# A change to a kernel

A Trainium2 kernel in raw Bass. Each change is traced through the code before it is run; then its result is given, and at the end why.

## The inputs

From the reference program:

~~~python
kernel_name = 'mk_flamingo_gated_d2_seqx_r8_606c4e'
~~~

The reference program's inputs, by name, type and shape:

~~~text
x: float32 [128, 64, 128]
ctx_1024: float32 [128, 64, 128]
mask_1x1xSxS2_ff0: float32 [1, 1, 64, 64]
mask_BxS2_bk1: bool [128, 64]
g_xattn: float32 [2]
g_ffn: float32 [2]
L0_xattn_Wq: float32 [128, 128]
L0_xattn_bq: float32 [128]
L0_xattn_Wk: float32 [128, 128]
L0_xattn_bk: float32 [128]
L0_xattn_Wv: float32 [128, 128]
L0_xattn_bv: float32 [128]
L0_xattn_Wo: float32 [128, 128]
L0_xattn_bo: float32 [128]
L0_ffn_router_w: float32 [8, 128]
L0_ffn_w_fc: float32 [8, 128, 512]
L0_ffn_b_fc: float32 [8, 512]
L0_ffn_w_proj: float32 [8, 512, 128]
L0_ffn_b_proj: float32 [8, 128]
L1_xattn_Wq: float32 [128, 128]
L1_xattn_bq: float32 [128]
L1_xattn_Wk: float32 [128, 128]
L1_xattn_bk: float32 [128]
L1_xattn_Wv: float32 [128, 128]
L1_xattn_bv: float32 [128]
L1_ffn_W1: float32 [512, 128]
L1_ffn_b1: float32 [512]
L1_ffn_W2: float32 [128, 512]
L1_ffn_b2: float32 [128]
~~~

## The kernel

This version passes the check below. Parts that the changes do not touch are left out, as marked.

~~~python
from contextlib import ExitStack
import concourse.bass as bass
from concourse import mybir
ALU = mybir.AluOpType
ACT = mybir.ActivationFunctionType
AX_X = mybir.AxisListType.X
F32 = mybir.dt.float32
F32R = mybir.dt.float32r
BF16 = mybir.dt.bfloat16
U8 = mybir.dt.uint8
U32 = mybir.dt.uint32
P = 128
BATCH, SEQ, DM = 128, 64, 128
NTOK = BATCH * SEQ
TILES = NTOK // P
QUAD = 4
SUPERS = TILES // QUAD
ST = QUAD * P
# ... lines 19 to 23 left out
LN_EPS = 1e-5
BANDS = 4
def layer0_attention(nc, ctx, d, g, sb, sem):
    x_sb = g["x_sb"]
    ident, tg = g["ident"], g["tanh_gates"]
    wq, wk, wv, wo, bq, bk, bv, bo, mask, ctx_in = (
        g["layer0"][n] for n in ("wq", "wk", "wv", "wo", "bq", "bk", "bv", "bo", "mask", "ctx_in"))
    qk_in, w_in, loaded, x_in = (g["layer0"][n] for n in ("qk_in", "w_in", "loaded", "x_in"))
    scales = g["layer0"]["scales"]
    stats, mean, rstd = g["stats"], g["mean"], g["rstd"]
    xn = sb("a_xn", [P, QUAD, DM], F32)
    xn_t = sb("a_xn_t", [P, ST], F32)
# ... lines 36 to 40 left out
    vals = [sb(f"a_vals{u}", [P, QUAD, 2, VB], F32) for u in range(2)]
    probs = sb("a_probs", [P, 4, HEADS, SEQ], F32)
    top = sb("a_top", [P, 4, HEADS], F32)
    probs_t = sb("a_probs_t", [P, 2, GROUPS, P], F32)
    rsum = sb("a_rsum", [P, HEADS], F32)
# ... lines 46 to 48 left out
    ps_s = ctx.enter_context(nc.psum_tensor("a_ps_s", [P, BANDS, 2, QUAD, SEQ], F32))
    ps_pt = [ctx.enter_context(nc.psum_tensor(f"a_ps_pt{j}", [P, 4, P], F32)) for j in range(2)]
    ps_1 = ctx.enter_context(nc.psum_tensor("a_ps_1", [P, QUAD, P], F32))
    ps_o = ctx.enter_context(nc.psum_tensor("a_ps_o", [P, 512], F32))
    held = sem("a_held")
    consts, own_set, bq_set = sem("a_consts"), sem("a_own_set"), sem("a_bq_set")
    xn_off, xn_ready = sem("a_xn_off"), sem("a_xn_ready")
    bo_added = sem("a_bo_added")
    xt_ps, ct_ps = sem("a_xt_ps"), sem("a_ct_ps")
    xt_sb, ct_sb = sem("a_xt_sb"), sem("a_ct_sb")
    q_ps, k_ps, q_sb, k_sb = sem("a_q_ps"), sem("a_k_ps"), sem("a_q_sb"), sem("a_k_sb")
    v_ps, v_sb = sem("a_v_ps"), sem("a_v_sb")
    s_ps, s_sb = sem("a_s_ps"), sem("a_s_sb")
    top_ready, shifted = sem("a_top_ready"), sem("a_shifted")
    pt_ps, pt_sb = sem("a_pt_ps"), sem("a_pt_sb")
    o_ps, rsum_ready, o_sb = sem("a_o_ps"), sem("a_rsum_ready"), sem("a_o_sb")
    ot_ps, ot_sb = sem("a_ot_ps"), sem("a_ot_sb")
    y_ps, y_sb, x_out, stats_out = (sem(f"a_{n}") for n in ("y_ps", "y_sb", "x_out", "stats_out"))
    ctx_view = d["ctx_1024"].rearrange("(a b) s c -> (b s) a c", b=2)
    def sweep(eng, step, before_first=None):
        for s in range(-1, 2):
            if s == 0 and before_first:
                before_first()
            step(s, s % 2)
        with eng.Fori(0, (SUPERS - 4) // 2) as i:
            step(i * 2 + 2, 0)
            step(i * 2 + 3, 1)
        for s in range(SUPERS - 2, SUPERS + 1):
            step(s, s % 2)
    def hold(eng):
        eng.sem_inc(held, 1)
    block = ctx.enter_context(nc.Block())
    @block.sync
    def _(sp):
        def step(s, u):
            nxt = s + 2
            if there(nxt, SUPERS) and later(nxt, 1):
                sp.wait_ge(loaded, nxt * 16)
                hold(sp)
                if later(nxt, 2):
                    sp.wait_ge(ct_ps, nxt - 1)
                    hold(sp)
                sp.dma_start(ctx_in[:, u], ctx_view[:, bass.ds(nxt * QUAD, QUAD), :]).then_inc(loaded, 16)
        sweep(sp, step)
# ... lines 93 to 188 left out
        def scores(j, u):
            for t in range(2):
                for i in range(BANDS):
                    for b in range(2):
                        at = slice(P * (j + t) + SEQ * b, P * (j + t) + SEQ * b + SEQ)
                        rows = slice(32 * i, 32 * i + 32)
                        mm = pe.matmul(ps_s[SEQ * b:SEQ * b + SEQ, i, t], q_t[rows, u, at], spread[rows, u, :, at],
                                       start=True, stop=True)
            return mm
# ... lines 198 to 283 left out
    def _(dve):
# ... lines 285 to 298 left out
        def step(s, u):
            for j in range(QUAD):
# ... lines 301 to 310 left out
                if there(s, SUPERS) and j == 0:
# ... lines 312 to 317 left out
                    for b in range(2):
                        for r in range(2):
                            src = ps_1[SEQ * b:SEQ * b + SEQ].rearrange("p t (g r e) -> p t g r e", r=2, e=DH)
                            bias = bv[SEQ * b:SEQ * b + SEQ].rearrange("p (g r e) -> p g r e", r=2, e=DH)
                            out = vals[u][SEQ * r:SEQ * r + SEQ, :, b].rearrange("p t (g w) -> p t g w", w=2 * VW)
                            dve.tensor_tensor(out[:, :, :, VW * r:VW * r + DH], src[:, :, :, r],
                                              bias[:, :, r].unsqueeze(1).broadcast_to([SEQ, QUAD, GROUPS, DH]),
                                              ALU.add).then_inc(v_sb, 1)
                if there(t, TILES):
                    dve.wait_ge(s_ps, s * 2 + j // 2 + 1)
                    if later(t, 4):
                        dve.wait_ge(pt_ps, t * 2 - 6)
                    dve.tensor_tensor(probs[:, j].rearrange("p (i k) q -> p i k q", i=BANDS), ps_s[:, :, j % 2],
                                      mask[:].unsqueeze(1).unsqueeze(1).broadcast_to([P, BANDS, QUAD, SEQ]),
                                      ALU.subtract).then_inc(s_sb, 1)
                    dve.wait_ge(s_sb, t + 1)
                    dve.tensor_reduce(top[:, j], probs[:, j], AX_X, ALU.max).then_inc(top_ready, 1)
                if there(t - 4, TILES) and j % 2:
                    dve.wait_ge(x_out, s * 2 + j // 2 - 1)
                    for k in range(2):
                        dve.bn_stats(row(stats, t - 5 + k), row(x_sb, t - 5 + k)).then_inc(stats_out, 1)
        sweep(dve, step, other_scales)
def sweep(eng, step, peeled=2):
    for s in range(-2, peeled):
        step(s, s % 2)
    with eng.Fori(0, (SUPERS - peeled - 2) // 2) as i:
        step(i * 2 + peeled, 0)
        step(i * 2 + peeled + 1, 1)
    for s in range(SUPERS - 2, SUPERS + 2):
        step(s, s % 2)
def there(n, count):
    return not isinstance(n, int) or 0 <= n < count
def later(n, least):
# ... lines 351 to 365 stand in the diff
    probs = sb("c_probs", [P, 2, QUAD, P], F32)
    rsum = sb("c_rsum", [P, 2, QUAD], F32)
    gain = sb("c_gain", [P, 2, QUAD], F32)
# ... lines 369 to 543 stand in the diff
CHUNKS = HID // P
def layer1_ffn(nc, ctx, d, g, sb, sem):
    x_sb, ident, tg = g["x_sb"], g["ident"], g["tanh_gates"]
    mean, rstd = g["mean"], g["rstd"]
    ROOMS = 4
    hid = sb("d_hid", [P, SUPERS, CHUNKS, ST], F32)
    wqt = sb("d_wqt", [P, 2, CHUNKS, P], BF16)
    wscale = g["wscale"]
    b1 = sb("d_b1", [P, CHUNKS], F32)
    b2 = sb("d_b2", [P, DM], F32)
    ext = g["ext"]
    peak = sb("d_peak", [P, 2], F32)
    both = sb("d_both", [2, 1], F32)
# ... lines 557 to 561 left out
    warm = sb("d_warm", [P, 1], F32)
# ... lines 563 to 567 left out
    scales = scale_buffers(sb, sem, "last")
    def qscale(dve, q, amax, namin, step, at):
        def then(ins, wait=True):
# ... lines 571 to 585 left out
    def bank(name):
        return ctx.enter_context(nc.psum_tensor(name, [P, CHUNKS, P], F32))
    ps_x = bank("d_ps_x")
# ... lines 589 to 598 left out
     h_scale, x_less, b2_added, t_ready, c_ready, hq_ready, y_ps, x_out, stored, warmed) = (sem("d_" + n) for n in names)
# ... lines 600 to 603 left out
    block = ctx.enter_context(nc.Block())
    @block.sync
    def _(sp):
        sp.dma_start(wqt[:], g["ffn_weights"]).then_inc(w_in, 16)
        sp.dma_start(b1[:], d["L1_ffn_b1"].rearrange("(a p) -> p a", p=P), allow_slow_non_contiguous=True).then_inc(w_in, 16)
        sp.dma_start(b2[:], d["L1_ffn_b2"].partition_broadcast(P)).then_inc(w_in, 16)
        for s in range(SUPERS):
            sp.wait_ge(x_out, s + 1)
            sp.dma_start(out_view[:, s * QUAD:s * QUAD + QUAD, :], x_sb[:, s * QUAD:s * QUAD + QUAD, :])\
                .then_inc(stored, 16)
        sp.wait_ge(stored, 16 * SUPERS)
    @block.gpsimd
    def _(pool):
        def normalise(n):
            if n >= ROOMS:
                pool.wait_ge(xt_ps, n - ROOMS + 1)
            four = slice(n * QUAD, n * QUAD + QUAD)
            room = xq32[:, n % ROOMS]
            pool.tensor_tensor(room, x_sb[:, four, :], mean[:, four].unsqueeze(2).broadcast_to([P, QUAD, DM]),
                               ALU.subtract).then_inc(x_less, 1)
            pool.wait_ge(x_less, n + 1)
            pool.tensor_tensor(room, room, rstd[:, four].unsqueeze(2).broadcast_to([P, QUAD, DM]),
                               ALU.mult).then_inc(n_ready, 1)
# ... lines 627 to 659 left out
        def evict_x(n):
            act.wait_ge(xt_ps, n + 1)
            if n >= 2:
                act.wait_ge(h_ps, n * 4 - 4)
            act.activation(xqt[:, n % 2], ps_x[:].rearrange("p a b -> p (a b)"), ACT.Identity,
                           bias=qs[0][:, 9:10]).then_inc(xt_sb, 1)
# ... lines 666 to 689 left out
        def transpose_x(n):
            pe.wait_ge(xq_ready, n + 1)
            if n >= 1:
                pe.wait_ge(xt_sb, n)
            for k in range(QUAD):
                mm = pe.transpose(ps_x[:, k], xq32[:, n % ROOMS, k], ident[:])
            mm.then_inc(xt_ps, 1)
# ... lines 697 to 740 left out
        at = qscale(dve, qs[0], peaks[:, 0:1], peaks[:, 1:2], qstep, 0)
# ... lines 742 to 754 left out
        at = qscale(dve, qs[1], hps[:, 0:1], hps[:, 1:2], qstep, at)
# ... lines 756 to 781 left out
EXPERTS = 8
RT = ST
REGION = NTOK + RT
ETILES = (2 * NTOK + EXPERTS * (RT - 1)) // RT
RW = DM + 4
SPARE = ETILES - 2 * NTOK // RT
PADDED = EXPERTS + SPARE
def mixture(nc, ctx, d, g, sb, sem):
    tokens_to = nc.dram_tensor("m_rows", (EXPERTS * REGION + SPARE * RT, RW), F32, kind="Internal").ap()
    results = g["results"] = nc.dram_tensor("m_results", (2 * NTOK + PADDED * RT, DM), F32, kind="Internal").ap()
# ... lines 792 to 795 left out
    g["keys_t"] = nc.dram_tensor("m_keys_t", (P, NTOK), F32, kind="Internal").ap()
    g["values"] = nc.dram_tensor("m_values", (P, TILES, DM), F32, kind="Internal").ap()
# ... lines 798 to 801 left out
def route(nc, ctx, d, g, sem, tokens_to, wall, ball, tables, ends):
    x_sb, ident, tg, mean, rstd = g["x_sb"], g["ident"], g["tanh_gates"], g["mean"], g["rstd"]
    def sb(name, shape, dt):
        return ctx.enter_context(nc.sbuf_tensor(name, shape, dt))
    CT = 2 * QUAD
    NCH = TILES // CT
    rows = sb("r_rows", [P, TILES, 2, RW], F32)
    xn = sb("r_xn", [P, 2, CT, DM], F32)
    xn_t = sb("r_xn_t", [P, 2, QUAD, P], F32)
# ... lines 811 to 815 left out
    logits, work, first, second = (sb(f"r_{n}", TE, F32) for n in ("logits", "work", "first", "second"))
# ... lines 817 to 823 left out
    before = sb("r_before", [P, P], BF16)
# ... lines 825 to 829 left out
    end = sb("r_end", [P, EXPERTS], F32)
# ... lines 831 to 845 left out
    keys_t = sb("r_keys_t", [P, 2, ST], F32)
    values = sb("r_values", [P, 2, QUAD, DM], F32)
    def bank(name, shape, dt=F32):
        return ctx.enter_context(nc.psum_tensor(name, shape, dt))
# ... lines 850 to 852 left out
    ps_w = bank("r_ps_w", [P, 4, P])
    ps_x, ps_k, ps_v0 = (bank(f"r_ps_{n}", [P, QUAD, P]) for n in ("x", "k", "v"))
# ... lines 855 to 864 left out
    def hold(eng):
        eng.sem_inc(held, 1)
# ... lines 867 to 872 left out
        end = eng.value_load(ends[0:1, e:e + 1], min_val=e * REGION, max_val=e * REGION + NTOK)
# ... lines 874 to 1194 left out
def experts(nc, ctx, d, g, sem, tokens_to, results, wall, ball, tables):
    ident = g["ident"]
    def sb(name, shape, dt):
        return ctx.enter_context(nc.sbuf_tensor(name, shape, dt))
    NR = RT // P
    ROWS, SETS = 6, 3
    weights = sb("e_weights", [P, SETS, 4, HID], F32R)
    rows_in = sb("e_rows", [P, ROWS, NR, RW], F32)
    bias = sb("e_bias", [P, ROWS, CHUNKS + 1], F32)
# ... lines 1204 to 1209 left out
    ps_x = ctx.enter_context(nc.psum_tensor("e_ps_x", [P, NR, P], F32))
    ps_h = [ctx.enter_context(nc.psum_tensor(f"e_ps_h{n}", [P, RT], F32)) for n in range(CHUNKS)]
    ps_y = [ctx.enter_context(nc.psum_tensor(f"e_ps_y{n}", [P, RT], F32)) for n in range(2)]
    ps_r = ctx.enter_context(nc.psum_tensor("e_ps_r", [P, NR, P], F32))
    names = ("xt_ps", "xt_hi", "xt_lo", "h_ps", "h_sb", "h_hi", "h_lo", "h_used", "yt_sb", "yr_ps", "to_ready", "y_sb")
    (xt_ps, xt_hi, xt_lo, h_ps, h_sb, h_hi, h_lo, h_used, yt_sb, yr_ps, to_ready, y_sb) = (sem("e_" + n) for n in names)
    r_in, b_in = ([sem(f"e_{n}_in{k}") for k in range(ROWS)] for n in "rb")
    w_in = [sem(f"e_w_in{k}") for k in range(SETS)]
    sent = [sem(f"e_sent{v}") for v in range(2)]
    with nc.Block() as block:
# ... lines 1220 to 1291 left out
        def _(pe):
            for t in range(-2, ETILES + 1):
# ... lines 1294 to 1315 left out
                for c in range(CHUNKS):
# ... lines 1317 to 1320 left out
                    if c == 0:
# ... lines 1322 to 1328 left out
                        if there(last, ETILES):
# ... lines 1330 to 1332 left out
                            for r in range(NR):
                                mm = pe.transpose(ps_r[:, r], yt[:, P * r:P * r + P], ident[:])
                            mm.then_inc(yr_ps, 1)
        @block.vector
        def _(dve):
            for t in range(-2, ETILES):
# ... lines 1339 to 1347 left out
                if there(n, ETILES):
                    split(0)
                if there(m, ETILES):
                    dve.wait_ge(xt_hi, m + 1)
                    if m >= 2:
                        dve.wait_ge(h_ps, m * 4 - 4)
                    dve.tensor_tensor(xt[:, m % 2, 1], ps_x[:].rearrange("p r t -> p (r t)"),
                                      xt[:, m % 2, 0].bitcast(F32), ALU.subtract).then_inc(xt_lo, 1)
                if there(n, ETILES):
# ... lines 1357 to 1493 stand in the diff
    x_sb, stats, ident, tg = g["x_sb"], g["stats"], g["ident"], g["tanh_gates"]
    w = g["layer0"] = {n: sb(f"a_{n}", [P, DM], F32) for n in ("wq", "wk", "wv", "wo", "bv", "bo")}
    w.update({n: sb(f"a_{n}", [P, 1], F32) for n in ("bq", "bk")})
    w["mask"] = sb("a_mask", [P, SEQ], F32)
    w["ctx_in"] = sb("a_ctx_in", [P, 2, QUAD, DM], F32)
    w.update({n: sem(f"a_{n}") for n in ("qk_in", "w_in", "loaded")})
    x_in = w["x_in"] = [sem(f"x_in{n}") for n in range(len(X_LOADS))]
    scales = w["scales"] = scale_buffers(sb, sem, "first")
    gates_in, ident_step, gates_ready = sem("gates_in"), sem("ident_step"), sem("gates_ready")
    x_view = d["x"].rearrange("(a b) s c -> (b s) a c", b=2)
    ctx_view = d["ctx_1024"].rearrange("(a b) s c -> (b s) a c", b=2)
    block = ctx.enter_context(nc.Block())
    @block.sync
    def _(sp):
        def load_x(n):
            first, end = X_LOADS[n]
            sp.dma_start(x_sb[:, first:end, :], x_view[:, first:end, :]).then_inc(x_in[n], 16)
        for n in range(FIRST // QUAD):
# ... lines 1512 to 1519 left out
        for n in "vo":
            sp.dma_start(w["w" + n][:], d["L0_xattn_W" + n]).then_inc(w["w_in"], 16)
# ... lines 1522 to 1528 left out
    def _(pool):
        pool.memset(ident[:], 0.0).then_inc(ident_step, 1)
        pool.wait_ge(ident_step, 1)
        pool.affine_select(out=ident[:], in_=ident[:], compare_op=ALU.not_equal, fill=1.0, base=0,
                           pattern=[[-1, P]], channel_multiplier=1).then_inc(ident_step, 1)
    @block.scalar
    def _(act):
        scales_on_act(act, scales, 0)
        act.wait_ge(gates_in, 32)
        act.activation(tg[:], tg[:], ACT.Tanh).then_inc(gates_ready, 1)
    @block.vector
    def _(dve):
        for n in range(FIRST // QUAD):
            dve.wait_ge(x_in[n], 16)
            for t in range(*X_LOADS[n]):
                dve.bn_stats(stats[:, t], x_sb[:, t]).then_inc(scales["stats_out"], 1)
        scales_on_dve(dve, g, scales, 0, slice(0, FIRST))
def scale_buffers(sb, sem, name):
    room = {n: sb(f"ln_{n}_{name}", [P, TILES], F32) for n in ("diff", "var")}
    room.update({n: sem(f"ln_{n}_{name}") for n in ("stats_out", "step", "var_ready", "std_ready", "done")})
    return room
def scales_on_dve(dve, g, room, nth, tiles):
    stats, mean, rstd = (g[n][:, tiles] for n in ("stats", "mean", "rstd"))
    diff, var = room["diff"][:, tiles], room["var"][:, tiles]
    step = room["step"]
    if nth or tiles.stop < TILES:
        dve.wait_ge(room["stats_out"], tiles.stop)
# ... lines 1556 to 1563 left out
    dve.tensor_scalar(var, var, 1.0 / DM, LN_EPS, ALU.mult, ALU.add).then_inc(step, 1)
    dve.wait_ge(step, nth * 6 + 6)
    dve.scalar_tensor_tensor(out=var, in0=diff, scalar=0.25, in1=var,
                             op0=ALU.mult, op1=ALU.add).then_inc(room["var_ready"], 1)
    dve.wait_ge(room["std_ready"], nth + 1)
    dve.reciprocal(rstd, var).then_inc(room["done"], 1)
def scales_on_act(act, room, nth, tiles=None):
    tiles = tiles or (slice(0, FIRST), slice(FIRST, TILES))[nth]
    act.wait_ge(room["var_ready"], nth + 1)
    act.activation(room["var"][:, tiles], room["var"][:, tiles], ACT.Sqrt).then_inc(room["std_ready"], 1)
def layernorm_scales(nc, ctx, d, g, sb, sem):
    g["uid"] = g["uid"] + 1
    room = scale_buffers(sb, sem, g["uid"])
    every = slice(0, TILES)
    block = ctx.enter_context(nc.Block())
    @block.vector
    def _(dve):
        scales_on_dve(dve, g, room, 0, every)
    @block.scalar
    def _(act):
        scales_on_act(act, room, 0, every)
def store_x(nc, ctx, d, g, sb, sem):
    stored = sem("stored")
    block = ctx.enter_context(nc.Block())
    @block.sync
    def _(sp):
# ... lines 1590 to 1596 stand in the diff
            "x_sb": whole.enter_context(nc.sbuf_tensor("x_sb", [P, TILES, DM], F32)),
            "stats": whole.enter_context(nc.sbuf_tensor("stats", [P, TILES, 6], F32)),
            "mean": whole.enter_context(nc.sbuf_tensor("mean", [P, TILES], F32)),
            "rstd": whole.enter_context(nc.sbuf_tensor("rstd", [P, TILES], F32)),
            "ext": whole.enter_context(nc.sbuf_tensor("ext", [P, 2, TILES], F32)),
            "wscale": whole.enter_context(nc.sbuf_tensor("wscale", [P, 2], F32)),
            "uid": 0,
            "ident": whole.enter_context(nc.sbuf_tensor("ident", [P, P], F32)),
            "tanh_gates": whole.enter_context(nc.sbuf_tensor("tanh_gates", [P, 4], F32)),
        }
        for group in stages or STAGES:
            with ExitStack() as shared:
                def sb(name, shape, dt):
                    return shared.enter_context(nc.sbuf_tensor(name, shape, dt))
                def sem(name):
                    group_sems.append(nc.alloc_semaphore(name=name))
                    return group_sems[-1]
                group_sems = []
                for stage in group:
                    with ExitStack() as ctx:
                        stage(nc, ctx, d, g, sb, sem)
# ... lines 1618 to 1639 left out
~~~

## The check

Each version is built for the chip and then run in the instruction-level simulator with its race detector on. The run must end, and the outputs must be finite and agree with the reference within bounds. A version can fail by a data race, a semaphore race, a deadlock, NaN or inf, wrong values, a read of memory that it has not written, or a refusal by the build. The simulator fills memory that was never written with NaN and refuses most reads of bytes that still belong to an earlier tile. The race detector takes semaphore waits and drains, with what follows from them, as order. Queue order serves between TensorE's matmuls and transposes, except in the row-tile case below; on another engine it does not order a compute instruction's write after an earlier compute instruction's read, whatever the distance. It also counts as data races, when nothing orders them, two engines on one PSUM bank and 32-partition quadrant, reads included; two matmuls from different row tiles of one tiling mode into one bank and quadrant; and two Pool instructions in which different Q7 cores both read or both write the same 16 partitions, the cores being counted from each operand's start partition. A wait on an engine's compute instruction covers its earlier compute instructions. Most reads of SBUF or PSUM bytes last written under another tensor's name are refused, padding included.

## Change 1, to the kernel above

~~~diff
--- before.py
+++ after.py
@@ -351,15 +351,28 @@
     return not isinstance(n, int) or n >= least
 def row(x, tile):
     return x[:, bass.ds(tile, 1), :].rearrange("p a c -> p (a c)")
+BATCHES = ((0, 1), (1, 2), (2, 3), (3, 7), (7, 11), (11, 16))
+SUMS_ON_DVE = 5
+TWO_LOADS = ((0, 1), (1, 2), (2, 3), (3, 5), (5, 7), (7, 10), (10, 13), (13, 16))
 def layer1_attention(nc, ctx, d, g, sb, sem):
     x_sb, ident, tg = g["x_sb"], g["ident"], g["tanh_gates"]
-    stats, mean, rstd = g["stats"], g["mean"], g["rstd"]
-    scales = g["gather"]["scales"]
-    early = g["layer1"]
-    wq, bq, mask_u8, keys_t, vals = (early[n] for n in ("wq", "bq", "mask_u8", "keys_t", "vals"))
-    w_in, m_in, k_in, v_in = (early[n] for n in ("w_in", "m_in", "k_in", "v_in"))
-    term_k, term_q, terms = (early[n] for n in ("term_k", "term_q", "terms"))
-    xn = sb("c_xn", [P, QUAD, DM], F32)
+    rstd, wscale, ext = g["rstd"], g["wscale"], g["ext"]
+    two = sb("c_two", [P, SUPERS, QUAD, 2, DM], F32)
+    w = sb("c_w", [P, 2, CHUNKS, P], F32)
+    wqt = sb("c_wqt", [P, 2, CHUNKS, P], BF16)
+    wpeak = sb("c_wpeak", [P, 2], F32)
+    wboth = sb("c_wboth", [2, 1], F32)
+    winv = sb("c_winv", [P, 2], F32)
+    magic = sb("c_magic", [P, 2], F32)
+    eps = sb("c_eps", [P, 1], F32)
+    warm = sb("c_warm", [P, 1], F32)
+    wq, bq = sb("c_wq", [P, DM], F32), sb("c_bq", [P, 1], F32)
+    keys_t, vals = sb("c_keys_t", [P, 2, ST], F32), sb("c_vals", [P, 2, QUAD, DM], F32)
+    term_k, term_q = sb("c_term_k", [65, 2, QUAD, 2, SEQ], BF16), sb("c_term_q", [65, P], BF16)
+    rows_in = sb("c_rows_in", [P, TILES, 6], F32)
+    mv = sb("c_mv", [P, TILES, 2], F32)
+    std = sb("c_std", [P, TILES], F32)
+    xn = sb("c_xn", [P, 2, QUAD, DM], F32)
     xn_t = sb("c_xn_t", [P, ST], F32)
     q = sb("c_q", [P, ST], F32)
     ntop = sb("c_ntop", [P, 2, QUAD], F32)
@@ -369,175 +382,312 @@
     probs_t = sb("c_probs_t", [P, QUAD, P], F32)
     def bank(name):
         return ctx.enter_context(nc.psum_tensor(name, [P, QUAD, P], F32))
-    ps_x, ps_q, ps_pt = (bank(f"c_ps_{n}") for n in ("x", "q", "pt"))
+    ps_x, ps_q, ps_pt, ps_w = (bank(f"c_ps_{n}") for n in ("x", "q", "pt", "w"))
     ps_s, ps_o = ([bank(f"c_ps_{n}{u}") for u in range(2)] for n in "so")
-    held, mask_ready = (sem(f"c_{n}") for n in ("held", "mask_ready"))
-    x_less, xn_ready, xt_ps, xt_sb = (sem(f"c_{n}") for n in ("x_less", "xn_ready", "xt_ps", "xt_sb"))
-    q_ps, q_sb = (sem(f"c_{n}") for n in ("q_ps", "q_sb"))
-    s_ps, top_step, top_ready, p_ready = (sem(f"c_{n}") for n in ("s_ps", "top_step", "top_ready", "p_ready"))
-    pt_ps, pt_sb, o_ps, gain_step, x_out, stats_out = (
-        sem(f"c_{n}") for n in ("pt_ps", "pt_sb", "o_ps", "gain_step", "x_out", "stats_out"))
-    def hold(eng):
-        eng.sem_inc(held, 1)
+    two_in = [sem(f"c_two_in{n}") for n in range(len(TWO_LOADS))]
+    k_in, m_in, v_in = ([sem(f"c_{n}_in{u}") for u in range(2)] for n in "kmv")
+    names = ("w_in", "q_in", "mask_cast", "consts", "terms", "wpeak_ready", "wrows_ps", "wboth_ready", "wpeaks_ps",
+             "wscaled", "winv_ready", "w_rounded", "w_clamped", "wt_ps", "wt_sb", "wt_out",
+             "dve_summed", "dve_added", "pool_summed", "pool_added", "rows_ready", "mv_ready", "std_ready", "rstd_ready",
+             "x_less", "xn_ready", "xt_ps", "xt_sb", "q_ps", "q_sb", "s_ps", "top_ready", "p_ready",
+             "pt_ps", "pt_sb", "o_ps", "gain_ready", "x_out", "stats_out", "warmed")
+    (w_in, q_in, mask_cast, consts, terms, wpeak_ready, wrows_ps, wboth_ready, wpeaks_ps,
+     wscaled, winv_ready, w_rounded, w_clamped, wt_ps, wt_sb, wt_out,
+     dve_summed, dve_added, pool_summed, pool_added, rows_ready, mv_ready, std_ready, rstd_ready,
+     x_less, xn_ready, xt_ps, xt_sb, q_ps, q_sb, s_ps, top_ready, p_ready,
+     pt_ps, pt_sb, o_ps, gain_ready, x_out, stats_out, warmed) = (sem("c_" + n) for n in names)
+    two_view = g["results"][0:2 * NTOK, :].rearrange("(t p k) c -> p t k c", p=P, k=2)
+    mask_rows = nc.dram_tensor("c_mask_rows", (SUPERS, ST), BF16, kind="Internal").ap()
+    weights_out = g["ffn_weights"] = nc.dram_tensor("c_weights_out", (P, 2, CHUNKS, P), BF16, kind="Internal").ap()
+    load_of = {s: n for n, (first, end) in enumerate(TWO_LOADS) for s in range(first, end)}
+    batch_of = {s: n for n, (first, end) in enumerate(BATCHES) for s in range(first, end)}
+    def tiles(s):
+        return slice(s * QUAD, s * QUAD + QUAD)
     block = ctx.enter_context(nc.Block())
     @block.sync
     def _(sp):
-        def step(s, u):
-            n = s + 2
-            if there(n, SUPERS) and later(n, 1):
-                sp.wait_ge(k_in, n * 16)
-                hold(sp)
-                if later(n, 2):
-                    sp.wait_ge(s_ps, n - 1)
-                    hold(sp)
-                sp.dma_start(keys_t[:, u], g["keys_t"][:, bass.ds(n * ST, ST)]).then_inc(k_in, 16)
-            n = s + 1
-            if there(n, SUPERS) and later(n, 1):
-                sp.wait_ge(v_in, n * 16)
-                hold(sp)
-                if later(n, 2):
-                    sp.wait_ge(o_ps, n - 1)
-                    hold(sp)
-                sp.dma_start(vals[:, 1 - u], g["values"][:, bass.ds(n * QUAD, QUAD), :]).then_inc(v_in, 16)
-        sweep(sp, step)
+        def load_two(n):
+            first, end = TWO_LOADS[n]
+            sp.dma_start(two[:, first:end].rearrange("p s t k c -> p (s t) k c"), two_view[:, QUAD * first:QUAD * end])\
+                .then_inc(two_in[n], 16)
+        def load_keys(n):
+            sp.dma_start(keys_t[:, n % 2], g["keys_t"][:, n * ST:n * ST + ST]).then_inc(k_in[n % 2], 16)
+        def load_mask(n):
+            sp.dma_start(term_k[0:1, n % 2].rearrange("p t b k -> p (t b k)"), mask_rows[n:n + 1, :])\
+                .then_inc(m_in[n % 2], 16)
+        def load_values(n):
+            sp.dma_start(vals[:, n % 2], g["values"][:, n * QUAD:n * QUAD + QUAD, :]).then_inc(v_in[n % 2], 16)
+        load_two(0)
+        sp.dma_start(w[:, 0], d["L1_ffn_W1"].rearrange("(a p) c -> p a c", p=P)).then_inc(w_in, 16)
+        sp.dma_start(w[:, 1], d["L1_ffn_W2"].rearrange("c (a p) -> c a p", p=P)).then_inc(w_in, 16)
+        load_two(1)
+        sp.dma_start(wq[:], d["L1_xattn_Wq"]).then_inc(q_in, 16)
+        sp.dma_start(bq[:], d["L1_xattn_bq"].rearrange("(p a) -> p a", a=1)).then_inc(q_in, 16)
+        load_two(2)
+        load_keys(0)
+        sp.wait_ge(mask_cast, 16)
+        sp.wait_ge(terms, 9)
+        load_mask(0)
+        load_mask(1)
+        load_two(3)
+        load_values(0)
+        load_two(4)
+        load_keys(1)
+        load_values(1)
+        for n in range(5, len(TWO_LOADS)):
+            load_two(n)
+        for n in range(2, SUPERS + 1):
+            if n < SUPERS:
+                sp.wait_ge(s_ps, n - 1)
+                load_keys(n)
+                load_mask(n)
+            if n > 2:
+                sp.wait_ge(o_ps, n - 2)
+                load_values(n - 1)
     @block.gpsimd
     def _(pool):
+        pool.dma_start(mask_rows, d["mask_BxS2_bk1"].rearrange("(s b) k -> s (b k)", s=SUPERS)).then_inc(mask_cast, 16)
+        pool.memset(magic[:, 0:1], MAGIC).then_inc(consts, 1)
+        pool.memset(magic[:, 1:2], -MAGIC).then_inc(consts, 1)
+        pool.memset(eps[:], LN_EPS).then_inc(consts, 1)
+        pool.memset(term_k[:], 0.0).then_inc(terms, 1)
+        pool.memset(term_q[:], 0.0).then_inc(terms, 1)
+        pool.wait_ge(terms, 2)
+        for u in range(2):
+            pool.memset(term_k[32:33, u, :, 1, :], -1e30).then_inc(terms, 1)
+            pool.memset(term_k[64:65, u, :, 0, :], -1e30).then_inc(terms, 1)
+        pool.memset(term_q[0:1, :], 1.0).then_inc(terms, 1)
+        pool.memset(term_q[32:33, 0:SEQ], 1.0).then_inc(terms, 1)
+        pool.memset(term_q[64:65, SEQ:P], 1.0).then_inc(terms, 1)
+        def add_results(n):
+            pool.wait_ge(two_in[load_of[n]], 16)
+            pool.tensor_tensor(two[:, n, :, 0], two[:, n, :, 0], two[:, n, :, 1], ALU.add).then_inc(pool_summed, 1)
+            pool.wait_ge(pool_summed, n - SUMS_ON_DVE + 1)
+            pool.tensor_tensor(x_sb[:, tiles(n)], x_sb[:, tiles(n)], two[:, n, :, 0], ALU.add).then_inc(pool_added, 1)
         def normalise(n):
-            if later(n, 1):
-                pool.wait_ge(xt_ps, n)
-            if isinstance(n, int) and n == FIRST // QUAD:
-                pool.wait_ge(scales["done"], 2)
-            four = bass.ds(n * QUAD, QUAD)
-            pool.tensor_tensor(xn[:], x_sb[:, four, :], mean[:, four].unsqueeze(2).broadcast_to([P, QUAD, DM]),
+            pool.wait_ge(rstd_ready, batch_of[n] + 1)
+            if n >= 2:
+                pool.wait_ge(xt_ps, n - 1)
+            pool.tensor_tensor(xn[:, n % 2], x_sb[:, tiles(n)], mv[:, tiles(n), 0:1].broadcast_to([P, QUAD, DM]),
                                ALU.subtract).then_inc(x_less, 1)
             pool.wait_ge(x_less, n + 1)
-            pool.tensor_tensor(xn[:], xn[:], rstd[:, four].unsqueeze(2).broadcast_to([P, QUAD, DM]),
+            pool.tensor_tensor(xn[:, n % 2], xn[:, n % 2], rstd[:, tiles(n)].unsqueeze(2).broadcast_to([P, QUAD, DM]),
                                ALU.mult).then_inc(xn_ready, 1)
+        pool.wait_ge(terms, 9)
         normalise(0)
-        g["gather"]["other_sums"](pool)
-        pool.wait_ge(m_in, 16)
-        def step(s, u):
-            n = s + 2
-            if there(n, SUPERS):
-                if not isinstance(n, int) or n:
-                    normalise(n)
-                if later(n, 2):
-                    pool.wait_ge(s_ps, n - 1)
-                    hold(pool)
-                pool.tensor_copy(term_k[0:1, u].rearrange("p t b k -> p (t b k)"),
-                                 mask_u8[:, bass.ds(n, 1)].rearrange("p a k -> p (a k)")).then_inc(mask_ready, 1)
-        sweep(pool, step)
+        add_results(5)
+        normalise(1)
+        add_results(6)
+        normalise(2)
+        for n in range(3, SUPERS):
+            if n + 4 < SUPERS:
+                add_results(n + 4)
+            normalise(n)
     @block.scalar
     def _(act):
-        act.wait_ge(w_in, 32)
-        def step(s, u):
-            if there(s - 1, SUPERS):
+        act.activation(warm[:], tg[:, 0:1], ACT.Square).then_inc(warmed, 1)
+        act.wait_ge(warmed, 1)
+        act.activation(warm[:], warm[:], ACT.Sqrt).then_inc(warmed, 1)
+        act.wait_ge(consts, 3)
+        def roots(n):
+            of = slice(BATCHES[n][0] * QUAD, BATCHES[n][1] * QUAD)
+            act.wait_ge(mv_ready, BATCHES[n][1] * QUAD)
+            act.activation(std[:, of], mv[:, of, 1], ACT.Sqrt, bias=eps[:, 0:1]).then_inc(std_ready, 1)
+        def evict_x(n):
+            act.wait_ge(xt_ps, n + 1)
+            if n >= 1:
+                act.wait_ge(q_ps, n)
+            act.activation(xn_t[:], ps_x[:].rearrange("p a b -> p (a b)"), ACT.Copy).then_inc(xt_sb, 1)
+        def evict_q(n):
+            act.wait_ge(q_ps, n + 1)
+            if n >= 1:
+                act.wait_ge(s_ps, n)
+            act.activation(q[:], ps_q[:].rearrange("p a b -> p (a b)"), ACT.Identity, bias=bq[:, 0:1]).then_inc(q_sb, 1)
+        roots(0)
+        evict_x(0)
+        roots(1)
+        act.wait_ge(q_in, 32)
+        evict_q(0)
+        roots(2)
+        act.wait_ge(winv_ready, 1)
+        for n in range(2):
+            act.activation(w[:, n], w[:, n], ACT.Identity, scale=winv[:, n:n + 1], bias=magic[:, 0:1]).then_inc(w_rounded, 1)
+        evict_x(1)
+        for s in range(SUPERS + 1):
+            u = s % 2
+            if s >= 1:
                 act.wait_ge(pt_ps, s)
-                if later(s - 1, 1):
+                if s >= 2:
                     act.wait_ge(o_ps, s - 1)
-                act.activation(probs_t[:], ps_pt[:], ACT.Copy).then_inc(pt_sb, 1)
-            if isinstance(s, int) and s == 0:
-                scales_on_act(act, scales, 1)
-            n = s + 1
-            if there(n, SUPERS):
-                act.wait_ge(q_ps, n + 1)
-                if later(n, 1):
-                    act.wait_ge(s_ps, n)
-                act.activation(q[:], ps_q[:].rearrange("p a b -> p (a b)"), ACT.Identity, bias=bq[:, 0:1]).then_inc(q_sb, 1)
-            if there(s, SUPERS):
+                act.activation(probs_t[:], ps_pt[:], ACT.Identity, scale=tg[:, 1:2]).then_inc(pt_sb, 1)
+            if s + 1 < SUPERS:
+                evict_q(s + 1)
+            if s < SUPERS:
                 act.wait_ge(top_ready, s + 1)
                 for k in range(QUAD):
                     act.activation(probs[:, u, k], ps_s[u][:, k], ACT.Exp, bias=ntop[:, u, k:k + 1],
                                    accum_out=rsum[:, u, k:k + 1]).then_inc(p_ready, 1)
-            n = s + 2
-            if there(n, SUPERS):
-                act.wait_ge(xt_ps, n + 1)
-                if later(n, 1):
-                    act.wait_ge(q_ps, n)
-                act.activation(xn_t[:], ps_x[:].rearrange("p a b -> p (a b)"), ACT.Copy).then_inc(xt_sb, 1)
-        sweep(act, step)
-        act.wait_ge(g["gather"]["wt_out"], 16)
+            if s + 2 < SUPERS:
+                evict_x(s + 2)
+            if s in (0, 4, 8):
+                roots(3 + s // 4)
+            if s == 1:
+                for n in range(2):
+                    act.wait_ge(wt_ps, n + 1)
+                    act.activation(wqt[:, n], ps_w[:], ACT.Identity, bias=magic[:, 1:2]).then_inc(wt_sb, 1)
+                act.wait_ge(wt_sb, 2)
+                act.dma_start(weights_out, wqt[:]).then_inc(wt_out, 16)
+        act.wait_ge(wt_out, 16)
     @block.tensor
     def _(pe):
-        pe.wait_ge(w_in, 32)
-        def step(s, u):
-            if there(s - 1, SUPERS):
+        def transpose_x(n):
+            pe.wait_ge(xn_ready, n + 1)
+            if n >= 1:
+                pe.wait_ge(xt_sb, n)
+            for k in range(QUAD):
+                mm = pe.transpose(ps_x[:, k], xn[:, n % 2, k], ident[:])
+            mm.then_inc(xt_ps, 1)
+        def queries(n):
+            pe.wait_ge(xt_sb, n + 1)
+            if n >= 1:
+                pe.wait_ge(q_sb, n)
+            pe.matmul(ps_q[:].rearrange("p a b -> p (a b)"), wq[:], xn_t[:], start=True, stop=True).then_inc(q_ps, 1)
+        def scores(n):
+            u = n % 2
+            pe.wait_ge(q_sb, n + 1)
+            pe.wait_ge(k_in[u], (n // 2 + 1) * 16)
+            pe.wait_ge(m_in[u], (n // 2 + 1) * 16)
+            if n >= 2:
+                pe.wait_ge(p_ready, n * 4 - 4)
+            for k in range(QUAD):
+                tok = slice(P * k, P * k + P)
+                pe.matmul(ps_s[u][:, k], q[:, tok], keys_t[:, u, tok], start=True, stop=False)
+                mm = pe.matmul(ps_s[u][:, k], term_q[:], term_k[:, u, k].rearrange("p b k -> p (b k)"),
+                               start=False, stop=True)
+            mm.then_inc(s_ps, 1)
+        pe.wait_ge(wpeak_ready, 2)
+        pe.transpose(ps_w[0:2, 0, :], wpeak[:], ident[:]).then_inc(wrows_ps, 1)
+        pe.wait_ge(wboth_ready, 1)
+        pe.transpose(ps_w[:, 1, 0:2], wboth[:].broadcast_to([2, P]), ident[0:2, 0:2]).then_inc(wpeaks_ps, 1)
+        transpose_x(0)
+        pe.wait_ge(q_in, 32)
+        queries(0)
+        pe.wait_ge(terms, 9)
+        scores(0)
+        transpose_x(1)
+        for s in range(SUPERS + 1):
+            u = s % 2
+            if s >= 1:
                 pe.wait_ge(p_ready, s * 4)
-                if later(s - 1, 1):
+                if s >= 2:
                     pe.wait_ge(pt_sb, s - 1)
                 for k in range(QUAD):
                     mm = pe.transpose(ps_pt[:, k], probs[:, 1 - u, k], ident[:])
                 mm.then_inc(pt_ps, 1)
-            n = s + 1
-            if there(n, SUPERS):
-                pe.wait_ge(xt_sb, n + 1)
-                if later(n, 1):
-                    pe.wait_ge(q_sb, n)
-                pe.matmul(ps_q[:].rearrange("p a b -> p (a b)"), wq[:], xn_t[:], start=True, stop=True)\
-                    .then_inc(q_ps, 1)
-            if there(s - 1, SUPERS):
+            if s + 1 < SUPERS:
+                queries(s + 1)
+            if s >= 1:
                 pe.wait_ge(pt_sb, s)
-                pe.wait_ge(v_in, s * 16)
-                if later(s - 1, 2):
+                pe.wait_ge(v_in[1 - u], ((s - 1) // 2 + 1) * 16)
+                if s >= 3:
                     pe.wait_ge(x_out, s * 4 - 8)
                 for k in range(QUAD):
                     mm = pe.matmul(ps_o[1 - u][:, k], probs_t[:, k], vals[:, 1 - u, k], start=True, stop=True)
                 mm.then_inc(o_ps, 1)
-            n = s + 2
-            if there(n, SUPERS):
-                pe.wait_ge(xn_ready, n + 1)
-                if later(n, 1):
-                    pe.wait_ge(xt_sb, n)
-                for k in range(QUAD):
-                    mm = pe.transpose(ps_x[:, k], xn[:, k], ident[:])
-                mm.then_inc(xt_ps, 1)
-            n = s + 1
-            if there(n, SUPERS):
-                pe.wait_ge(q_sb, n + 1)
-                pe.wait_ge(k_in, n * 16 + 16)
-                pe.wait_ge(mask_ready, n + 1)
-                if later(n, 2):
-                    pe.wait_ge(p_ready, n * 4 - 4)
-                for k in range(QUAD):
-                    tok = slice(P * k, P * k + P)
-                    pe.matmul(ps_s[1 - u][:, k], q[:, tok], keys_t[:, 1 - u, tok], start=True, stop=False)
-                    mm = pe.matmul(ps_s[1 - u][:, k], term_q[:],
-                                   term_k[:, 1 - u, k].rearrange("p b k -> p (b k)"),
-                                   start=False, stop=True)
-                mm.then_inc(s_ps, 1)
-        sweep(pe, step, peeled=4)
+            if s + 2 < SUPERS:
+                transpose_x(s + 2)
+            if s + 1 < SUPERS:
+                scores(s + 1)
+            if s == 1:
+                for n in range(2):
+                    pe.wait_ge(w_clamped, n + 1)
+                    if n:
+                        pe.wait_ge(wt_sb, 1)
+                    for c in range(CHUNKS):
+                        mm = pe.transpose(ps_w[:, c], w[:, n, c], ident[:])
+                    mm.then_inc(wt_ps, 1)
     @block.vector
     def _(dve):
-        def step(s, u):
-            if there(s - 1, SUPERS):
+        def add_results(n):
+            dve.wait_ge(two_in[load_of[n]], 16)
+            dve.tensor_tensor(two[:, n, :, 0], two[:, n, :, 0], two[:, n, :, 1], ALU.add).then_inc(dve_summed, 1)
+            dve.wait_ge(dve_summed, n + 1)
+            dve.tensor_tensor(x_sb[:, tiles(n)], x_sb[:, tiles(n)], two[:, n, :, 0], ALU.add).then_inc(dve_added, 1)
+        def rows_of(n):
+            if n < SUMS_ON_DVE:
+                dve.wait_ge(dve_added, n + 1)
+            else:
+                dve.wait_ge(pool_added, n - SUMS_ON_DVE + 1)
+            for t in range(n * QUAD, n * QUAD + QUAD):
+                dve.bn_stats(rows_in[:, t], x_sb[:, t]).then_inc(rows_ready, 1)
+            for t in range(n * QUAD, n * QUAD + QUAD):
+                dve.wait_ge(rows_ready, t + 1)
+                dve.bn_aggr(mv[:, t], rows_in[:, t]).then_inc(mv_ready, 1)
+        def factors(n):
+            of = slice(BATCHES[n][0] * QUAD, BATCHES[n][1] * QUAD)
+            dve.wait_ge(std_ready, n + 1)
+            dve.reciprocal(rstd[:, of], std[:, of]).then_inc(rstd_ready, 1)
+        def step(s, batch=None):
+            u = s % 2
+            if 1 <= s <= SUPERS:
                 dve.wait_ge(p_ready, s * 4)
-                dve.reciprocal(gain[:, 1 - u], rsum[:, 1 - u]).then_inc(gain_step, 1)
-                dve.wait_ge(gain_step, s * 2 - 1)
-                dve.tensor_scalar(gain[:, 1 - u], gain[:, 1 - u], tg[:, 1:2], None, ALU.mult).then_inc(gain_step, 1)
-            if there(s, SUPERS):
+                dve.reciprocal(gain[:, 1 - u], rsum[:, 1 - u]).then_inc(gain_ready, 1)
+            if s < SUPERS:
                 dve.wait_ge(s_ps, s + 1)
-                if later(s, 2):
+                if s >= 2:
                     dve.wait_ge(p_ready, s * 4 - 4)
-                dve.tensor_reduce(ntop[:, u], ps_s[u][:], AX_X, ALU.max).then_inc(top_step, 1)
-                dve.wait_ge(top_step, s + 1)
-                dve.tensor_scalar(ntop[:, u], ntop[:, u], -1.0, None, ALU.mult).then_inc(top_ready, 1)
+                dve.tensor_reduce(ntop[:, u], ps_s[u][:], AX_X, ALU.max, negate=True).then_inc(top_ready, 1)
+            if batch is not None:
+                factors(batch)
             p = s - 2
-            if there(p, SUPERS):
-                dve.wait_ge(gain_step, p * 2 + 2)
+            if p >= 0:
+                dve.wait_ge(gain_ready, p + 1)
                 dve.wait_ge(o_ps, p + 1)
                 for k in range(QUAD):
-                    xs = row(x_sb, p * QUAD + k)
+                    xs = x_sb[:, p * QUAD + k]
                     dve.scalar_tensor_tensor(out=xs, in0=ps_o[u][:, k], scalar=gain[:, u, k:k + 1], in1=xs,
                                              op0=ALU.mult, op1=ALU.add).then_inc(x_out, 1)
                 for k in range(QUAD):
                     dve.wait_ge(x_out, p * 4 + 1 + k)
-                    tile = p * QUAD + k
-                    dve.bn_stats(row(stats, tile), row(x_sb, tile)).then_inc(stats_out, 1)
-                four = bass.ds(p * QUAD, QUAD)
+                    dve.bn_stats(g["stats"][:, p * QUAD + k], x_sb[:, p * QUAD + k]).then_inc(stats_out, 1)
                 for e, op in enumerate((ALU.max, ALU.min)):
-                    dve.tensor_reduce(g["ext"][:, e, four], x_sb[:, four, :], AX_X, op).then_inc(stats_out, 1)
-        g["gather"]["other_rows"](dve)
-        sweep(dve, step)
+                    dve.tensor_reduce(ext[:, e, tiles(p)], x_sb[:, tiles(p)], AX_X, op).then_inc(stats_out, 1)
+        dve.wait_ge(w_in, 32)
+        for n in range(2):
+            dve.tensor_reduce(wpeak[:, n:n + 1], w[:, n].rearrange("p a b -> p (a b)"), AX_X, ALU.max,
+                              apply_absolute_value=True).then_inc(wpeak_ready, 1)
+        add_results(0)
+        rows_of(0)
+        dve.wait_ge(wrows_ps, 1)
+        dve.tensor_reduce(wboth[:], ps_w[0:2, 0], AX_X, ALU.max).then_inc(wboth_ready, 1)
+        factors(0)
+        add_results(1)
+        rows_of(1)
+        dve.wait_ge(wpeaks_ps, 1)
+        dve.tensor_scalar(wscale[:], ps_w[:, 1, 0:2], 1.0 / 127.0, 1e-8, ALU.mult, ALU.max).then_inc(wscaled, 1)
+        factors(1)
+        dve.wait_ge(wscaled, 1)
+        dve.reciprocal(winv[:], wscale[:]).then_inc(winv_ready, 1)
+        add_results(2)
+        rows_of(2)
+        factors(2)
+        add_results(3)
+        rows_of(3)
+        for n in range(2):
+            dve.wait_ge(w_rounded, n + 1)
+            dve.tensor_scalar(w[:, n], w[:, n], MAGIC - 127.0, MAGIC + 127.0, ALU.max, ALU.min).then_inc(w_clamped, 1)
+        add_results(4)
+        rows_of(4)
+        step(0)
+        rows_of(5)
+        rows_of(6)
+        for s in range(1, SUPERS + 2):
+            step(s, 3 + (s - 1) // 4 if s in (1, 5, 9) else None)
+            if s + 6 < SUPERS and s < 8:
+                rows_of(s + 6)
+            if s == 8:
+                rows_of(14)
+                rows_of(15)
 MAGIC = 12582912.0
 QMIN, QMAX = -128.0, 127.0
 HID = 512
@@ -1357,137 +1507,6 @@
                     split(1)
                     split(2)
                     split(3)
-TWO_LOADS = ((0, 1), (1, 2), (2, 3), (3, 6), (6, 9), (9, 12), (12, 14), (14, 16))
-def gather(nc, ctx, d, g, sb, sem):
-    x_sb, stats, ident, wscale = g["x_sb"], g["stats"], g["ident"], g["wscale"]
-    two = sb("f_two", [P, SUPERS, QUAD, 2, DM], F32)
-    w = sb("f_w", [P, 2, CHUNKS, P], F32)
-    wt = sb("f_wt", [P, 2, CHUNKS, P], BF16)
-    wpeak = sb("f_wpeak", [P, 2], F32)
-    wpeaks = sb("f_wpeaks", [P, 2], F32)
-    winv = sb("f_winv", [P, 2], F32)
-    magic = sb("f_magic", [P, 2], F32)
-    two_in = [sem(f"f_two_in{n}") for n in range(len(TWO_LOADS))]
-    added, summed, x_out = sem("f_added"), sem("f_summed"), sem("f_x_out")
-    w_in, consts, wpeak_ready, wpeaks_ready, scaled, w_ready, clamped, wt_ps, wt_sb, wt_out = (
-        sem("f_" + n) for n in ("w_in", "consts", "wpeak_ready", "wpeaks_ready", "scaled", "w_ready", "clamped",
-                                "wt_ps", "wt_sb", "wt_out"))
-    scales = scale_buffers(sb, sem, "mid")
-    ps_w = [ctx.enter_context(nc.psum_tensor(f"f_ps_w{n}", [P, CHUNKS, P], F32)) for n in range(2)]
-    view = g["results"][0:2 * NTOK, :].rearrange("(t p k) c -> p t k c", p=P, k=2)
-    wt_dram = g["ffn_weights"] = nc.dram_tensor("f_wt_dram", (P, 2, CHUNKS, P), BF16, kind="Internal").ap()
-    early = g["layer1"] = {
-        "wq": sb("c_wq", [P, DM], F32), "bq": sb("c_bq", [P, 1], F32),
-        "mask_u8": sb("c_mask_u8", [1, SUPERS, ST], U8),
-        "keys_t": sb("c_keys_t", [P, 2, ST], F32), "vals": sb("c_vals", [P, 2, QUAD, DM], F32),
-        "term_k": sb("c_term_k", [65, 2, QUAD, 2, SEQ], BF16), "term_q": sb("c_term_q", [65, P], BF16)}
-    early.update({n: sem(f"c_{n}") for n in ("w_in", "m_in", "k_in", "v_in", "terms")})
-    def sum_two(pool, n):
-        four = slice(*TWO_LOADS[n])
-        pool.wait_ge(two_in[n], 16)
-        pool.tensor_tensor(two[:, four, :, 0], two[:, four, :, 0], two[:, four, :, 1], ALU.add).then_inc(added, 1)
-    def add_to_x(dve, n):
-        first, end = TWO_LOADS[n]
-        xs = x_sb[:, first * QUAD:end * QUAD, :].rearrange("p (s t) c -> p s t c", t=QUAD)
-        if n == FIRST_LOADS:
-            dve.wait_ge(two_in[n], 16)
-            dve.tensor_tensor(two[:, first:end, :, 0], two[:, first:end, :, 0], two[:, first:end, :, 1], ALU.add)\
-                .then_inc(summed, 1)
-            dve.wait_ge(summed, 1)
-        else:
-            dve.wait_ge(added, n + 1 if n < FIRST_LOADS else n)
-        dve.tensor_tensor(xs, xs, two[:, first:end, :, 0], ALU.add).then_inc(x_out, 1)
-    def row_stats(dve, n):
-        first, end = TWO_LOADS[n]
-        dve.wait_ge(x_out, n + 1)
-        for t in range(first * QUAD, end * QUAD):
-            dve.bn_stats(stats[:, t], x_sb[:, t]).then_inc(scales["stats_out"], 1)
-    FIRST_LOADS = FIRST // QUAD
-    assert TWO_LOADS[FIRST_LOADS][0] == FIRST_LOADS
-    def other_sums(pool):
-        for n in range(FIRST_LOADS + 1, len(TWO_LOADS)):
-            sum_two(pool, n)
-    def other_rows(dve):
-        for n in range(FIRST_LOADS, len(TWO_LOADS)):
-            add_to_x(dve, n)
-            if n > FIRST_LOADS:
-                row_stats(dve, n - 1)
-        row_stats(dve, len(TWO_LOADS) - 1)
-        scales_on_dve(dve, g, scales, 1, slice(FIRST, TILES))
-    g["gather"] = {"other_sums": other_sums, "other_rows": other_rows, "scales": scales, "wt_out": wt_out}
-    block = ctx.enter_context(nc.Block())
-    @block.sync
-    def _(sp):
-        sp.dma_start(w[:, 0], d["L1_ffn_W1"].rearrange("(a p) c -> p a c", p=P)).then_inc(w_in, 16)
-        sp.dma_start(w[:, 1], d["L1_ffn_W2"].rearrange("c (a p) -> c a p", p=P)).then_inc(w_in, 16)
-        for n, (first, end) in enumerate(TWO_LOADS):
-            if n == FIRST_LOADS:
-                sp.dma_start(early["wq"][:], d["L1_xattn_Wq"]).then_inc(early["w_in"], 16)
-                sp.dma_start(early["bq"][:], d["L1_xattn_bq"].rearrange("(p a) -> p a", a=1)).then_inc(early["w_in"], 16)
-                sp.dma_start(early["mask_u8"][:], d["mask_BxS2_bk1"].rearrange("(a s b) k -> a s (b k)", a=1, s=SUPERS))\
-                    .then_inc(early["m_in"], 16)
-                sp.dma_start(early["keys_t"][:, 0], g["keys_t"][:, 0:ST]).then_inc(early["k_in"], 16)
-                sp.dma_start(early["vals"][:, 0], g["values"][:, 0:QUAD, :]).then_inc(early["v_in"], 16)
-            sp.dma_start(two[:, first:end].rearrange("p s t k c -> p (s t) k c"), view[:, QUAD * first:QUAD * end])\
-                .then_inc(two_in[n], 16)
-    @block.gpsimd
-    def _(pool):
-        pool.memset(magic[:, 0:1], MAGIC).then_inc(consts, 1)
-        pool.memset(magic[:, 1:2], -MAGIC).then_inc(consts, 1)
-        pool.wait_ge(consts, 2)
-        term_k, term_q, terms = early["term_k"], early["term_q"], early["terms"]
-        pool.memset(term_k[:], 0.0).then_inc(terms, 1)
-        pool.memset(term_q[:], 0.0).then_inc(terms, 1)
-        pool.wait_ge(terms, 2)
-        for u in range(2):
-            pool.memset(term_k[32:33, u, :, 1, :], -1e30).then_inc(terms, 1)
-            pool.memset(term_k[64:65, u, :, 0, :], -1e30).then_inc(terms, 1)
-        pool.memset(term_q[0:1, :], 1.0).then_inc(terms, 1)
-        pool.memset(term_q[32:33, 0:SEQ], 1.0).then_inc(terms, 1)
-        pool.memset(term_q[64:65, SEQ:P], 1.0).then_inc(terms, 1)
-        pool.wait_ge(terms, 9)
-        pool.wait_ge(wpeak_ready, 2)
-        pool.partition_all_reduce(wpeaks[:], wpeak[:], P, bass.bass_isa.ReduceOp.max).then_inc(wpeaks_ready, 1)
-        for n in range(FIRST_LOADS):
-            sum_two(pool, n)
-    @block.scalar
-    def _(act):
-        act.wait_ge(consts, 2)
-        for n in range(2):
-            act.wait_ge(scaled, 2)
-            act.activation(w[:, n], w[:, n], ACT.Identity, scale=winv[:, n:n + 1], bias=magic[:, 0:1]).then_inc(w_ready, 1)
-        scales_on_act(act, scales, 0)
-        for n in range(2):
-            act.wait_ge(wt_ps, n + 1)
-            act.activation(wt[:, n], ps_w[n][:], ACT.Identity, bias=magic[:, 1:2]).then_inc(wt_sb, 1)
-        act.wait_ge(wt_sb, 2)
-        act.dma_start(wt_dram, wt[:]).then_inc(wt_out, 16)
-    @block.tensor
-    def _(pe):
-        for n in range(2):
-            pe.wait_ge(clamped, n + 1)
-            for c in range(CHUNKS):
-                mm = pe.transpose(ps_w[n][:, c], w[:, n, c], ident[:])
-            mm.then_inc(wt_ps, 1)
-    @block.vector
-    def _(dve):
-        dve.wait_ge(w_in, 32)
-        for n in range(2):
-            dve.tensor_reduce(wpeak[:, n:n + 1], w[:, n].rearrange("p a b -> p (a b)"), AX_X, ALU.max,
-                              apply_absolute_value=True).then_inc(wpeak_ready, 1)
-        dve.wait_ge(wpeaks_ready, 1)
-        dve.tensor_scalar(wscale[:], wpeaks[:], 1.0 / 127.0, 1e-8, ALU.mult, ALU.max).then_inc(scaled, 1)
-        dve.wait_ge(scaled, 1)
-        dve.reciprocal(winv[:], wscale[:]).then_inc(scaled, 1)
-        for n in range(FIRST_LOADS):
-            add_to_x(dve, n)
-            if n:
-                row_stats(dve, n - 1)
-        row_stats(dve, FIRST_LOADS - 1)
-        scales_on_dve(dve, g, scales, 0, slice(0, FIRST))
-        for n in range(2):
-            dve.wait_ge(w_ready, n + 1)
-            dve.tensor_scalar(w[:, n], w[:, n], MAGIC - 127.0, MAGIC + 127.0, ALU.max, ALU.min).then_inc(clamped, 1)
 FIRST = 3 * QUAD
 X_LOADS = [(t, t + QUAD) for t in range(0, FIRST, QUAD)] + [(t, t + 13) for t in range(FIRST, TILES, 13)]
 def setup(nc, ctx, d, g, sb, sem):
@@ -1590,7 +1609,7 @@
         sp.dma_start(d["out"].rearrange("(a b) s c -> (b s) a c", b=2), g["x_sb"][:]).then_inc(stored, 16)
         sp.wait_ge(stored, 16)
 STAGES = ((setup, layer0_attention), (layernorm_scales,), (mixture,),
-          (gather, layer1_attention), (layer1_ffn,))
+          (layer1_attention,), (layer1_ffn,))
 def flamingo(nc, d, stages=None):
     with ExitStack() as whole:
         g = {
~~~

### Trace

1. Hunks in order.
- Hunk 1 adds `BATCHES`, `SUMS_ON_DVE`, `TWO_LOADS` and new SBUF tensors `two`, `w`, `wqt`, `wpeak`, `wboth`, `eps`, `rows_in`, `mv`, `std`, and a double `xn`.
- Hunk 2 adds bank `ps_w`, about 55 semaphores, DRAM `mask_rows` and `weights_out`, and rewrites all five queues unrolled.
- Hunk 3 removes `gather`, with its `early` tensors and the "mid" scales.
- Hunk 4 takes `gather` out of `STAGES`.

2. Names and space. `names` and the unpacked tuple list the same entries in the same order. `g["ffn_weights"]`, which `layer1_ffn` loads, is now set by `weights_out`. `wscale`, `ext` and `g["stats"]` are still written. `two` takes 65536 bytes per partition, the other new tensors roughly 33 KB and `x_sb` 32768, far under 208 KiB. PSUM holds x, q, pt, w, s0, s1, o0, o1: eight tensors of 2048 bytes, exactly eight banks.

3. Weight peaks. DVE reduces `w` into `wpeak` after `w_in` 32. PE waits `wpeak_ready` 2 and writes `ps_w[0:2, 0, :]`; DVE reads it after `wrows_ps` 1. Could the second transpose meet that read in the same bank? PE first executes `pe.wait_ge(wboth_ready, 1)`, which follows the read. Its output [128, 2] carries both peaks on every partition, and `wscale` reads it after `wpeaks_ps`. The first chunk transpose waits for `w_clamped` 1, a later DVE instruction, so row tiles and readers of `ps_w` are ordered.

4. Quantising. ACT waits `winv_ready` 1, DVE clamps after `w_rounded`, and PE transposes after `w_clamped`. The second group waits `wt_sb` 1, the DMA waits `wt_sb` 2, and ACT ends on `wt_out` 16. `magic` and `eps` are covered by `act.wait_ge(consts, 3)`.

5. Mask. The cast DMA is issued from Pool, the SWDGE side, where the Trainium skill's DMA page places casts. 128 x 64 bytes become 16 rows of 512, in the (t b k) order of `term_k`. SP waits `mask_cast` 16 and `terms` 9; the increments are 2 + 4 + 3 = 9, so row 0 is overwritten only after the zero memset. Later `load_mask(n)` waits `s_ps` n-1, meaning scores n-2 finished. Semaphores are split by parity: for n=2, `m_in[0]` must reach 32, and no other load of that parity is in flight.

6. Results sum. DVE adds supers 0..4 with `dve_summed` n+1. Pool adds 5..15 with `pool_summed` n-4: 1 for n=5, 11 for n=15. `load_of` gives loads 0, 1, 2, 3, 3 for the first five. Pool emits 5, 6, then 7 to 15 in the loop, ending at n=11, so each is added once. `rows_of(5)` waits `pool_added` 1 and `rows_of(15)` waits 11. The values match.

7. Statistics. `bn_aggr` waits `rows_ready` t+1 and gives mean and population variance. `roots` waits `mv_ready` 4, 8, 12, 28, 44, 64 and adds eps by the bias. `factors(n)` waits `std_ready` n+1. Pool's `rstd_ready` wait is on a DVE instruction later than the `bn_aggr`, so `mv` is ordered as well. The strided reads are legal.

8. Does the opening deadlock? DVE rows 0 come before the `wrows_ps` wait, which needs only `wpeak_ready`. `factors(0)` needs `roots(0)`, ACT's first real job. Then normalise(0), transpose_x(0), evict_x(0), roots(1), factors(1). `roots(2)` follows evict_q(0), which needs queries(0) and `q_in`; SP issues those loads without waiting. The w rounding follows and DVE clamps. `step(0)` needs scores(0), which by then has q, keys 0 and mask 0. `evict_x(1)` needs normalise(1), after add_results(5), whose load 4 is unconditional. This closes.

9. Batch 3. ACT at s=0 runs evict_q(1), the exponentials, evict_x(2), then roots(3) with `mv_ready` 28. DVE has rows 5 and 6 between step(0) and step(1). Row 6 needs `pool_added` 2, after normalise(1), which needs only batch 1. `step(1, 3)` then gets `std_ready` 4. PE at s=1 waits for normalise(3), which gets `rstd_ready` 4 inside that step; besides `std_ready` 4 the step needs only `s_ps` 2 and `p_ready` 4, both of s=0. No cycle.

10. Batches 4 and 5. ACT at s=4 needs 44, that is rows up to 10, emitted after step(4). Row 10 needs Pool's add at n=6, behind normalise(5), which has batch 3 and `xt_ps` 4. normalise(7) needs factors(4) in step(5), and PE asks for it at s=5, after `s_ps` 6. At s=8 ACT needs 64: rows 14 and 15 follow step(8), and Pool's add 15 sits behind normalise(10), batch 4, `xt_ps` 9 from PE s=6. factors(5) in step(9) precedes PE's need for super 11. This chain advances too.

11. Pieces of s=1. PE waits `wt_sb` 1 at the end of its s=1. ACT reaches that eviction after evict_x(3), whose transpose PE has already issued. DVE clamped before step(0).

12. Buffer reuse.
- `ps_s[u]`: scores(n) waits `p_ready` 4n-4, the exponentials of n-2; DVE's maximum precedes those through `top_ready`.
- `ps_o`: at s=3 `x_out` 4 covers super 0.
- `probs_t` waits `o_ps` s-1; `probs` is released by `pt_ps` s; `ps_pt` by `pt_sb` s-1.
- `ps_x`, `xn_t`, `ps_q` and `q` each wait the count n of their reader.
- `xn[n % 2]` waits `xt_ps` n-1.
- `vals`: load n-1 waits `o_ps` n-2, so at n=3 super 0 is finished.

13. Same-engine write after read: `gain[:, 1 - u]` at step s replaces the buffer read in step s-1 by the four `scalar_tensor_tensor`. Is that ordered? The loop `dve.wait_ge(x_out, p * 4 + 1 + k)` reached p*4+4 in step s-1, so yes. `rsum` is rewritten by ACT after `top_ready` s+1, which follows the reciprocal of step s-1. `ntop` waits `p_ready` 4s-4.

14. `x_sb`: stores of super p at step p+2 follow `o_ps` p+1, hence Pool's normalise of p. The `ext` reductions follow `x_out` p*4+4. The last step, 17, has p=15 and `gain_ready` 16, produced at step 16.

15. Arithmetic. The gate moved from `gain` to `scale=tg[:, 1:2]` on `probs_t`; the product with 1/`rsum` is unchanged. `negate=True` replaces multiplication by -1. Whether the builder's signature takes it is not shown; `apply_absolute_value` is of the same family. `bn_aggr` on a [P, 6] row is another new operand form.

16. No fault was found. The riskiest new access is the many-use bank `ps_w`, closed by `pe.wait_ge(wboth_ready, 1)`, `pe.wait_ge(w_clamped, n + 1)` and `pe.wait_ge(wt_sb, 1)`; next is the `gain` rewrite, closed by the `x_out` waits. The remaining doubt is builder acceptance of `negate` and of the cast between DRAM tensors. The forecast is a pass.

Verdict before the run: it passes the check (chance of passing: 87 in 100).

### Result

The version passed the check. It also gave the right result on a Trainium2 chip.

## Why change 1 passed

A near version failed with a data race:

~~~text
RaceCondition: Serialization hazard (Pool instruction with Q7 core 0 writing SBUF partitions 32-47 then Pool instruction with Q7 core 2 writing SBUF partitions 32-47): the earlier instruction is Pool instruction #508 and engine Pool is only synchronized with Pool instructions through #502 when the current instruction issues; two Q7 cores both reading, or both writing, the same 16 SBUF partitions at the same time can corrupt data and hang the Pool engine (seen on trn2 hardware). Make the Pool engine wait for the earlier instruction's completion before it issues the current one.
Earlier instruction:
[cut]
~~~

From that version to this one:

~~~diff
--- before.py
+++ after.py
@@ -474,4 +474,5 @@
             pool.tensor_tensor(xn[:, n % 2], xn[:, n % 2], rstd[:, tiles(n)].unsqueeze(2).broadcast_to([P, QUAD, DM]),
                                ALU.mult).then_inc(xn_ready, 1)
+        pool.wait_ge(terms, 9)
         normalise(0)
         add_results(5)
~~~

The easiest place to break is the start of the Pool queue. `term_k[32:33, ...]` and `term_q[32:33, 0:SEQ]` are memset from partition 32, so Q7 core 0 writes inside 32-47. `normalise(0)` then writes `xn` from partition 0, where core 2 holds 32-47. Its wait on `rstd_ready` does not cover the seven late memsets: ACT waits only `consts` 3 and Pool itself only `terms` 2.

`pool.wait_ge(terms, 9)` before `normalise(0)` waits for all nine memsets. The near version lacks only that line. Its message names core 0 then core 2 writing 32-47, with Pool synchronized through #502 and the earlier instruction #508. If the memsets are numbered consecutively, #502 is `term_q[:]` and #508 is the `term_q[32:33, 0:SEQ]` memset. The later one is likely the subtract into `xn`, since the message is cut.

The rule, stated by the message: Pool must wait for an earlier instruction when different cores both read or both write the same 16 partitions. The GPSIMD page agrees that consecutive Pool instructions are no barrier between cores. The removed `gather` had the same wait after its memsets. The near version on a chip: not run.

The trace in hindsight. The forecast was right. Yet no step tests the Pool wait that decides it: step 5 uses `terms` 9 only for SP, and step 16 ranks `ps_w` and `gain` as riskiest. Steps 3 and 8 to 14 close the bank, deadlock and reuse questions.

Step 2, "the other new tensors roughly 33 KB": the new ones sum to 23,592 bytes; about 33 KB needs the retained `xn_t`, `q`, `probs` and `probs_t`.

Step 8, "load 4 is unconditional": `load_two(4)` stands behind `sp.wait_ge(mask_cast, 16)` and `sp.wait_ge(terms, 9)`. Neither depends on that load, so the conclusion holds.

The result settles the doubts of steps 15 and 16: `negate=True`, `bn_aggr` on one row and the DRAM-to-DRAM cast are accepted.

To carry over. When Pool work is moved or added behind memsets that start at a nonzero partition, map each operand's Q7 cores from its own start partition and find the wait that covers the earlier instruction, even if the two tensors share no bytes.
